# A change to a kernel

A Trainium2 kernel in raw Bass for eight cores. Each change is traced through the code before it is run; then its result is given, and at the end why.

## The inputs

From the reference program:

~~~python
kernel_name = 'mk_macaron_d1_jaxref_r2_fcdcc5'
_drawn_inputs = setup_inputs
def setup_inputs(seed: int=0):
    np.random.seed(seed)
    _w = jnp.asarray
    def _L0_attn_setup():
        import jax, jax.numpy as jnp
        import numpy as np
        import math
        B, T, D, H = (2, 1024, 512, 16)
        DH = D // H
        def _rope_tensor(t, dh):
            pos = jnp.arange(t, dtype=jnp.float32)
            angles = pos[:, None] / 10000.0 ** (jnp.arange(0, dh, 2, dtype=jnp.float32) / dh)
            rope = jnp.stack([jnp.cos(angles), jnp.sin(angles)], axis=-1).reshape(t, dh)
            return rope
        def _rotate(x):
            return jnp.stack([-x[..., 1::2], x[..., 0::2]], axis=-1).reshape(x.shape)
        key = jax.random.key(seed)
        k1, k2, k3 = jax.random.split(key, 3)
        x = jax.random.normal(k1, (B, T, D), dtype=jnp.float32)
        Wqkv = jax.random.normal(k2, (3 * D, D), dtype=jnp.float32) * 0.02
        bqkv = jnp.zeros((3 * D,), dtype=jnp.float32)
        Wproj = jax.random.normal(k3, (D, D), dtype=jnp.float32) * 0.02
        bproj = jnp.zeros((D,), dtype=jnp.float32)
        return {'x': x, 'Wqkv': Wqkv, 'bqkv': bqkv, 'Wproj': Wproj, 'bproj': bproj}
    _L0_attn_in = _L0_attn_setup()
    def _L0_ffn_setup():
        import jax, jax.numpy as jnp
        import numpy as np
        D_MODEL = 512
        M = 64
        INNER = 16
        key = jax.random.key(seed)
        ks = jax.random.split(key, 9)
        def init(k, shape, fan_in):
            bound = 1.0 / np.sqrt(fan_in)
            return jax.random.uniform(k, shape, jnp.float32, -bound, bound)
        x = jax.random.normal(ks[0], (16, 2048, D_MODEL), dtype=jnp.float32)
        Win = init(ks[1], (D_MODEL, M), D_MODEL)
        bin_ = init(ks[2], (M,), D_MODEL)
        W1 = init(ks[3], (M, INNER), 1)
        b1 = init(ks[4], (M, INNER), 1)
        W2 = init(ks[5], (M, INNER), INNER)
        b2 = init(ks[6], (M,), INNER)
        Wout = init(ks[7], (M, D_MODEL), M)
        bout = init(ks[8], (D_MODEL,), M)
        return {'x': x, 'Win': Win, 'bin_': bin_, 'W1': W1, 'b1': b1, 'W2': W2, 'b2': b2, 'Wout': Wout, 'bout': bout}
    _L0_ffn_in = _L0_ffn_setup()
    _d = {'L0_attn_x': _L0_attn_in['x'], 'L0_attn_Wqkv': _L0_attn_in['Wqkv'], 'L0_attn_bqkv': _L0_attn_in['bqkv'], 'L0_attn_Wproj': _L0_attn_in['Wproj'], 'L0_attn_bproj': _L0_attn_in['bproj'], 'L0_ffn_Win': _L0_ffn_in['Win'], 'L0_ffn_bin_': _L0_ffn_in['bin_'], 'L0_ffn_W1': _L0_ffn_in['W1'], 'L0_ffn_b1': _L0_ffn_in['b1'], 'L0_ffn_W2': _L0_ffn_in['W2'], 'L0_ffn_b2': _L0_ffn_in['b2'], 'L0_ffn_Wout': _L0_ffn_in['Wout'], 'L0_ffn_bout': _L0_ffn_in['bout']}
    _x0 = _d['L0_attn_x']
    _d['L0_attn_x'] = jax.random.normal(jax.random.fold_in(jax.random.key(seed), 1), (4, 2048, 512), dtype=_x0.dtype)
    del _x0
    return _d
def setup_inputs(seed=0):
    import zlib
    import numpy as np
    out = dict(_drawn_inputs(seed))
    spreads = {'L0_attn_bqkv': (0.0, 0.1), 'L0_attn_bproj': (0.0, 0.1)}
    factors = {'L0_ffn_bin_': 8.0}
    for name, (base, spread) in spreads.items():
        noise = np.random.default_rng([zlib.crc32(name.encode()), seed]).standard_normal(out[name].shape)
        drawn = base * np.exp(spread * noise) if base else spread * noise
        out[name] = jnp.asarray(drawn.astype(out[name].dtype))
    for name, factor in factors.items():
        out[name] = (out[name] * factor).astype(out[name].dtype)
    return out
~~~

## The kernel

This version passes the check below. Parts that the changes do not touch are left out, as marked.

~~~python
from contextlib import ExitStack
import numpy as np
import concourse.bass as bass
from concourse import mybir
F32 = mybir.dt.float32
F32R = mybir.dt.float32r
BF16 = mybir.dt.bfloat16
ALU = mybir.AluOpType
ACT = mybir.ActivationFunctionType
AX_X = mybir.AxisListType.X
P = 128
B, S, D, H = 4, 2048, 512, 16
DH = D // H
CORES = 8
PARTNERS = CORES // B
M, INNER = 64, 16
KC = D // P
GT = 4
GTOK = GT * P
OWN = S // PARTNERS
KG = S // GTOK
QG = OWN // GTOK
HG = 4
NHG = H // HG
NE = M * INNER // P
# ... lines 26 to 32 left out
TURNED = [(j, half) for j in range(GT) for half in range(2) if half == 1 or j in OWN_TILES]
HALVES = len(TURNED)
TURNED_THROUGH = [sum(x[0] <= j for x in TURNED) for j in range(GT)]
TURNED_SLOTS, PARTS_SLOTS = 2, 2
MULS_THROUGH = [2 * n for n in TURNED_THROUGH]
T_USES = [("turn", n, kc) for n in range(2) for kc in range(KC)]
F_USES = [("s",)] + [("hidden", j) for j in range(NE)] + [("inner",)] + [("ffn", j) for j in range(GT)]
Q_USES = [("qkv", j, n) for j in range(GT) for n in range(2) if n > 0 or j in OWN_TILES] + [
    ("qkv", j, 2) for j in range(GT)]
WISH = (6, 6, 0, 6, 0)
class FirstClock:
# ... lines 44 to 49 left out
        self.done = {}
# ... lines 51 to 53 left out
    def bank(self, kind):
        return {"turn": "t", "qkv": "q", "turn_qk": "r"}.get(kind, "f")
    def needs(self, g, x):
        kind, *n = x
        at = {"s": [(g, *T_USES[KC - 1])], "hidden": [(g, "s")], "inner": [(g, "hidden", NE - 1)],
              "ffn": [(g, "inner"), (g - 1, "stats", 1)],
              "qkv": [(g, *T_USES[-1])]}.get(kind, [])
        if kind == "stats":
            at = [(g, "ffn", GT - 1)] if n == [1] else [(g - 2, "norm", 1)]
        elif kind == "norm":
            at = [(g, "stats", *n), (g - 1, "turn", n[0], KC - 1)]
        elif kind == "turn":
            at = [(g, "norm", n[0]), (g - 1, *(Q_USES[-1] if n[0] == 1 else F_USES[0]))]
        elif kind == "qkv" and n[1] < 2:
            at = at + [(g - 1, "rope", n[0])]
        elif kind == "rope":
            at = [(g, "qkv", n[0], 1)]
        elif kind == "turn_qk":
            at = [(g, "rope", TURNED[n[0]][0])]
        ready = max([self.done.get(y, 1e9) for y in at if y[0] >= 0], default=0.0)
# ... lines 74 to 79 left out
    def take(self, g, x):
# ... lines 81 to 99 left out
def first_steps():
# ... lines 101 to 110 left out
    while any(streams):
# ... lines 112 to 114 left out
        clock.take(*x)
        out.append(x)
    return out
def norms_and_projections(nc, sem, small, ps, w, x_in_all, x_mid, q_t, k_t, v_all):
    steps = first_steps()
    turns = [(g, *x) for g, x in steps if x[0] == "turn"]
    turn_at = {x: n for n, x in enumerate(turns)}
# ... lines 122 to 125 left out
    stats, mean_var, var_eps, std, rstd = (small[n] for n in ("stats", "mean_var", "var_eps", "std", "rstd"))
    with ExitStack() as ctx:
        def sb(n, shape, dt=F32):
            return ctx.enter_context(nc.sbuf_tensor("f_" + n, shape, dt))
        hid = sb("hid", [P, NE, GTOK])
        inner = sb("inner", [P, GTOK])
# ... lines 132 to 138 stand in the diff
        rope = sb("rope", [P, 2, GT, 2, 2, DH])
        masks32 = sb("masks32", [P, 2, PARTNERS * P])
        qkv = sb("qkv", [P, GT, 3 * D])
        stage = qkv
        turned_in = sb("turned_in", [P, TURNED_SLOTS, 2 * D])
        products = sb("products", [P, 2, 2 * D])
        qk_parts = sb("qk_parts", [P, PARTS_SLOTS, 2, GTOK], F32R)
        sel32 = products[:, 0, :].rearrange("p (e q) -> p e q", e=NE)
        win32 = products[:, 1, 0:KC * P].rearrange("p (k m) -> p k m", k=KC)
        ps_t, ps_f, ps_q, ps_r = (ps[:, 2 * n:2 * n + 2, :] for n in range(4))
# ... lines 149 to 182 left out
        def sync_part(sp, load_first_operands):
# ... lines 184 to 200 left out
            for dst, src in loads:
                sp.dma_start(dst, src).then_inc(weights_in, 16)
# ... lines 203 to 210 left out
            def store_qk(g, some):
                for h in some:
                    tile, half = TURNED[h]
                    at_tokens = bass.ds(GTOK * g + P * tile if half else P * (GT * g + tile) // PARTNERS, P)
                    sp.wait_ge(r_free, g * HALVES + (R_BANKS + h + 1))
                    for part in range(2):
                        dst = (k_t if half else q_t)[:, part, :, at_tokens]
                        sp.dma_start(dst.rearrange("h p s -> p h s"),
                                     qk_parts[:, h % PARTS_SLOTS, part, :].bitcast(F32).rearrange(
                                         "p (h s) -> p h s", h=NHG)).then_inc(qk_out[h % PARTS_SLOTS], 16)
            def store_v(g):
                sp.wait_ge(q_free, g * len(q_uses) + (Q_BANKS + len(q_uses)))
                sp.dma_start(v_all[tokens(g), :].rearrange("(j p) d -> p j d", p=P),
                             qkv[:, :, 2 * D:3 * D]).then_inc(v_out, 16)
# ... lines 225 to 229 left out
            def reload_x(g):
                half, slot = slot_of(g)
                if g + 2 < KG:
                    sp.wait_ge(x_out[slot], half * 16 + 16)
                    sp.wait_ge(xn_done[1], g * GT + GT)
                    load_x(g + 2, slot)
            def store_x(g):
                _, slot = slot_of(g)
                wait_f_taken(sp, g, ("ffn", GT - 1))
                rows = bass.ds(g * GTOK // PARTNERS, GTOK // PARTNERS)
# ... lines 240 to 254 left out
        def gpsimd_part(pool):
            def rotate(g, j):
                half, slot = slot_of(g)
                if j == 0:
                    pool.wait_ge(rope_in[slot], half * 16 + 16)
                    pool.wait_ge(sel_set, 1)
                pool.wait_ge(q_free, g * len(q_uses) + (Q_BANKS + q_uses.index(("qkv", j, 1)) + 1))
                pool.wait_ge(rope_done, g * GT + (1 + j))
                for n in range(0 if j in OWN_TILES else 1, 2):
                    src = qkv[:, j, n * D:n * D + D].rearrange("p (h t i) -> p h t i", h=H, t=2)
                    for m in range(2):
                        table = rope[:, slot, j, n, m, :].rearrange("p (t i) -> p t i", t=2).unsqueeze(1)
                        dst = products[:, m, n * D:n * D + D].rearrange("p (h t i) -> p h t i", h=H, t=2)
                        pool.tensor_tensor(dst, src if m == 0 else src[:, :, ::-1, :],
                                           table.broadcast_to([P, H, 2, DH // 2]), ALU.mult).then_inc(rope_mul, 1)
# ... lines 270 to 281 left out
        def tensor_part(pe, beside):
# ... lines 283 to 287 left out
            def turn(g, n, kc):
# ... lines 289 to 292 left out
                for j in range(GT):
                    mm = pe.transpose(ps_t[:, use % 2, P * j:P * j + P], xn[:, n, j, P * kc:P * kc + P], ident[:, :])
                mm.then_inc(t_done, 1)
            def inputs(g):
# ... lines 297 to 300 left out
                for kc in range(KC):
                    for w_part, x_part in SPLITS:
                        mm = pe.matmul(ps_f[:, use % 2, :], win[:, w_part, kc, :], xt[:, 0, x_part, kc, :],
                                       start=kc == 0 and (w_part, x_part) == SPLITS[0],
                                       stop=kc == KC - 1 and (w_part, x_part) == SPLITS[-1])
                mm.then_inc(f_done, 1)
# ... lines 307 to 314 left out
            def inner_out(g):
                use = f_uses.index(("inner",))
                wait_f_taken(pe, g, ("hidden", NE - 1))
                pe.wait_ge(weights_in, 16 * N_LOADS)
                wait_f_bank(pe, g, use)
                for j in range(NE):
                    lane = slice(DH * (j % 4), DH * (j % 4) + DH)
                    mm = pe.matmul(ps_f[lane, use % 2, :], w2[:, j, :], hid[:, j, :], start=j < 4, stop=j >= NE - 4)
                mm.then_inc(f_done, 1)
# ... lines 324 to 330 left out
            def project(g, j, n):
# ... lines 332 to 342 left out
                mm.then_inc(q_done, 1)
            def turn_heads(g, h):
# ... lines 345 to 348 left out
                for hg in range(NHG):
                    mm = pe.transpose(ps_r[:, h % 2, P * hg:P * hg + P],
                                      turned_in[:, tile % TURNED_SLOTS, D * half + P * hg:D * half + P * hg + P],
                                      ident[:, :])
                mm.then_inc(r_done, 1)
# ... lines 354 to 359 left out
        def scalar_part(act, beside):
# ... lines 361 to 363 left out
            def feed_forward_weights():
                act.wait_ge(win_in, 32)
                act.copy(win[:, 0, :, :], win32[:, :, :]).then_inc(win_high, 1)
                act.wait_ge(sel_in, 16)
                act.copy(sel[:, :, :], sel32[:, :, :]).then_inc(sel_set, 1)
            def masks():
                act.wait_ge(masks_in, 16)
                act.copy(ident_bf[:, :], ident[:, :]).then_inc(masks_set, 1)
                act.copy(masks_bf[:, :, :], masks32[:, :, :]).then_inc(masks_set, 1)
# ... lines 373 to 375 left out
            def turn(g, n, kc):
                use = turn_at[g, "turn", n, kc]
                act.wait_ge(t_done, T_DONE_CREDIT + use + 1)
                if kc == 0:
                    if n == 0:
                        act.wait_ge(f_done, g * n_f + (F_DONE_CREDIT - n_f + f_uses.index(("s",)) + 1))
                    else:
                        act.wait_ge(q_done, g * len(q_uses) + Q_DONE_CREDIT)
                act.copy(xt[:, n, 0, kc, :], ps_t[:, use % 2, :]).then_inc(t_first, 1)
# ... lines 385 to 400 left out
            def turn_heads(g, h):
# ... lines 402 to 404 left out
                act.copy(qk_parts[:, slot, 0, :], ps_r[:, h % 2, :]).then_inc(r_first, 1)
# ... lines 406 to 415 left out
        def vector_part(dve, beside):
# ... lines 417 to 422 left out
            def statistics(g, n):
                half, slot = slot_of(g)
                def tick(m):
                    dve.wait_ge(ticks[n], g * NORM_TICKS + m)
                if n == 0 and g > 0:
                    dve.wait_ge(x_in[slot], (half + slot) * 16)
# ... lines 429 to 487 left out
            def rotate(g, j):
                dve.wait_ge(rope_mul, g * MULS_THROUGH[-1] + MULS_THROUGH[j])
                before = j - TURNED_SLOTS
                dve.wait_ge(r_done, g * HALVES + R_DONE_CREDIT + TURNED_THROUGH[before]
# ... lines 492 to 496 left out
            def turn_heads(g, h):
                parts = qk_parts[:, h % PARTS_SLOTS, :, :]
# ... lines 499 to 512 left out
        def normalised(eng):
            eng.wait_ge(t_free, T_BANKS + len(turns))
            for owner in f_free:
                eng.wait_ge(f_free[owner], SLOT_CREDIT + KG * f_per[owner])
            for slot in range(2):
                eng.wait_ge(x_out[slot], 16 * (KG // 2))
# ... lines 519 to 521 left out
        def values_stored(eng, groups):
            eng.wait_ge(v_out, V_OUT_CREDIT + 16 * groups)
        def rotated(eng):
            eng.wait_ge(rope_mul, KG * MULS_THROUGH[-1])
        def projected(eng):
            eng.wait_ge(q_free, Q_BANKS + KG * len(q_uses))
        def banks_free(eng):
            eng.wait_ge(q_free, Q_BANKS + KG * len(q_uses))
            eng.wait_ge(r_free, R_BANKS + KG * HALVES)
        def masks_ready(eng):
            eng.wait_ge(masks_set, 2)
        def stored(eng, groups=KG):
# ... lines 534 to 537 left out
        return {"steps": steps, "sync": sync_part, "gpsimd": gpsimd_part, "tensor": tensor_part, "scalar": scalar_part,
                "vector": vector_part, "projected": projected, "normalised": normalised, "rotated": rotated,
                "values_stored": values_stored, "heads_stored": heads_stored, "masks_ready": masks_ready,
                "banks_free": banks_free, "stored": stored}
M_BANKS, ST_BANKS = (0, 1, 2), (3, 4, 5)
Y_BANK, DEN_BANK = 6, 7
PROB_SLOTS, SUM_SLOTS = 4, 2
QUAD = 4
SUM_LAG = 2
ROWS_LAG = 7
# ... lines 548 to 554 stand in the diff
PAIRED = (0, P)
def first_query(g, t):
    return P * max(0, t // PARTNERS - GT * g)
def off_diagonal(g, t):
    return t // PARTNERS < GT * g
def tiles_of(g):
    return range(KEY_TILES * (g + 1))
def adder(hg, g):
    return "vector" if (hg, g) == UNITS[-1] else "gpsimd"
def pieces_of(hg):
    return [(r, r + FT) for r in range(0, GT, FT)] if hg == NHG - 1 else [(0, GT)]
# ... lines 566 to 575 left out
    for n, (hg, g) in enumerate(UNITS):
# ... lines 577 to 616 left out
def attention(nc, sem, steps, before, consts, ps, w, q_t, k_t, v_all, yt_all, memory):
# ... lines 618 to 626 left out
    tile_at = {x: n for n, x in enumerate(tiles)}
# ... lines 628 to 637 left out
    for x in steps:
# ... lines 639 to 642 left out
        elif x[0] == "take":
            sums_before[x] = n_sums
    q_sb, k_sb, v_sb, probs, sums, y_den = (memory[n] for n in ("q_sb", "k_sb", "v_sb", "probs", "sums", "y_den"))
    ident, ident_bf, masks_bf, ones = (consts[n] for n in ("ident", "ident_bf", "masks_bf", "ones"))
    chunk_max, halves, neg_parts = (consts[n] for n in ("chunk_max", "halves", "neg_parts"))
    ones_set = sem("ones_set")
    qk_in = [[sem("qk_in%d_%d" % (a, g)) for g in range(QG)] for a in range(2)]
    v_in = [[sem("v_in%d_%d" % (a, g)) for g in range(QG)] for a in range(2)]
    scored, max_free, rows_taken = sem("scored"), sem("max_free"), sem("rows_taken")
    negated, high_done, high_back, rows_ready = sem("negated"), sem("high_done"), sem("high_back"), sem("rows_ready")
    st_done, exp_done, sums_used = sem("st_done"), sem("exp_done"), sem("sums_used")
    adds_done = {engine: sem("adds_done_" + engine) for engine in ("gpsimd", "vector")}
    tile_used = sem("tile_used")
# ... lines 656 to 662 stand in the diff
        eng.wait_ge(adds_done[adder(hg, g)], nth[adder(hg, g), hg, g, t])
    def add_through(x):
        some = next(s for s in sum_groups(x[1]) if x[2] in s)
        return x[0], x[1], max(x[2], some[1])
    def main_done(eng, hg):
        last = (hg, QG - 1, tiles_of(QG - 1)[-1])
        eng.wait_ge(st_done, nth["st", *last, HG - 1])
        eng.wait_ge(tile_used, tile_at[last] + 1)
    def divided(g, first):
        return [x[2:] for x in steps if x[:2] == ("divide", NHG - 1)].index((g, first)) + 1
    def max_banks_free(eng):
        eng.wait_ge(max_free, count["chunk"])
        eng.wait_ge(rows_taken, count["rows"])
    def y_stored(eng, hg, g):
        n = unit_at[hg, g]
# ... lines 678 to 708 stand in the diff
            sp.dma_start(yt_all[g, hg, :, :], y_den[:, n % 2, 0, :]).then_inc(y_out[n % 2], 16)
        for hg, g in UNITS:
            if g == QG - 1 and hg + 2 < NHG:
                main_done(sp, hg)
                for half in range(QG):
                    load_qk(sp, hg + 2, half)
                    load_v(sp, hg + 2, half)
            if hg < NHG - 1:
# ... lines 717 to 731 stand in the diff
        first = group_of[x]
        some = next(s for s in sum_groups(g) if t in s)
        c0 = first_query(g, t)
        out = sums[:, slot_of_group[first], :, c0:]
        if t == some[1]:
            n = groups.index(first)
            if n >= SUM_SLOTS:
                eng.wait_ge(sums_used, n - SUM_SLOTS + 1)
            source = probs[:, tile_at[hg, g, t - 1] % PROB_SLOTS, :, c0:]
        else:
            wait_adds(eng, hg, g, t - 1)
            source = out
        eng.wait_ge(exp_done, nth["st", hg, g, t, HG - 1])
        eng.tensor_tensor(out, source, probs[:, tile_at[x] % PROB_SLOTS, :, c0:], ALU.add)\
           .then_inc(adds_done[adder(hg, g)], 1)
    def divide(eng, hg, g, first):
# ... lines 748 to 751 left out
        eng.tensor_tensor(y, y, y_den[:, n % 2, 1, P * first:P * end], ALU.mult)\
           .then_inc(last_y_done if hg == NHG - 1 else y_done, 1)
    def wait_max_bank(pe, n):
        if n >= len(M_BANKS):
            user = top_kind[n - len(M_BANKS)]
            pe.wait_ge(max_free if user[0] == "chunk" else rows_taken, nth[user])
    def chunk(pe, hg, g, h, r, c):
        n, a = nth["top", hg, g, h, r, c] - 1, hg % 2
        if h == 0 and r == 0 and c == 0:
            operand_wait(pe, hg, g)
        if n == 0:
            before["normalised"](pe)
            before["masks_ready"](pe)
# ... lines 765 to 773 stand in the diff
        mm.then_inc(scored, 1)
    def rows(pe, hg, g, h):
        n = nth["top", hg, g, h] - 1
        wait_max_bank(pe, n)
        pe.wait_ge(rows_ready, nth["low", hg, g, h])
        for r in range(GT):
            mm = pe.transpose(ps[0:ONES_ROWS, M_BANKS[n % len(M_BANKS)], P * r:P * r + P],
                              neg_parts[:, row_slot[hg, g, h], r, :], ident[:, :])
        mm.then_inc(scored, 1)
    def scores_t(pe, hg, g, t, h):
        n, a = nth["st", hg, g, t, h] - 1, hg % 2
        if n == 0:
            before["banks_free"](pe)
        if t == 0 and h == 0 and (hg, g) in ROWS_SET:
            pe.wait_ge(ones_set, ROWS_SET[hg, g])
        if t == 0:
            pe.wait_ge(rows_taken, nth["rows", hg, g, h])
        if n >= len(ST_BANKS):
# ... lines 792 to 798 stand in the diff
            mm = pe.matmul(out[:, c0:c0 + P], ident_bf[:, :], masks_bf[:, 1, P * partner:P * partner + P],
                           start=False, stop=True)
        mm.then_inc(st_done, 1)
    def products(pe, hg, g, t):
        x, a = (hg, g, t), hg % 2
        if t == 0:
            for half in range(g + 1):
                pe.wait_ge(v_in[a][half], (hg // 2 + 1) * 16)
            if unit_at[hg, g] > 0:
                of = UNITS[unit_at[hg, g] - 1]
                pe.wait_ge(y_taken, nth["take", *of])
        pe.wait_ge(exp_done, nth["st", hg, g, t, HG - 1])
# ... lines 811 to 817 stand in the diff
    def denominators(pe, kind, hg, g, t):
        x = (hg, g, t)
        c0 = first_query(g, t)
        if kind == "sum":
            some = next(s for s in sum_groups(g) if t in s)
            wait_adds(pe, hg, g, some[-1])
            source = sums[:, slot_of_group[x], :, :]
        else:
            source = probs[:, tile_at[x] % PROB_SLOTS, :, :]
        step = (kind, hg, g, t)
        for h in range(HG):
            mm = pe.matmul(ps[DH * h:DH * h + DH, DEN_BANK, c0:GTOK], ones[:, :], source[:, h, c0:GTOK],
                           start=step == den_first[hg, g], stop=step == den_last[hg, g])
        mm.then_inc(sums_used if kind == "sum" else tile_used, 1)
    def tensor_step(pe, kind, *x):
        if kind == "chunk":
            chunk(pe, *x)
        elif kind == "rows":
            rows(pe, *x)
# ... lines 837 to 839 left out
            products(pe, *x)
        elif kind in ("sum", "den"):
            denominators(pe, kind, *x)
    def scalar_step(act, kind, *x):
        if kind == "rows":
# ... lines 845 to 851 stand in the diff
            n, tile = nth["st", hg, g, t, h] - 1, tile_at[hg, g, t]
            if h == 0 and tile >= PROB_SLOTS:
                earlier = tiles[tile - PROB_SLOTS]
                act.wait_ge(tile_used, tile - PROB_SLOTS + 1)
                if earlier in group_of:
                    wait_adds(act, *add_through(earlier))
            c0 = first_query(g, t)
            if n == 0:
                before["projected"](act)
                before["rotated"](act)
            act.wait_ge(st_done, n + 1)
            act.activation(probs[:, tile % PROB_SLOTS, h, c0:GTOK], ps[:, ST_BANKS[n % len(ST_BANKS)], c0:GTOK], ACT.Exp)\
               .then_inc(exp_done, 1)
        elif kind == "take":
            hg, g = x
            n = unit_at[x]
            act.wait_ge(tile_used, tile_at[hg, g, tiles_of(g)[-1]] + 1)
# ... lines 869 to 872 left out
            act.copy(y_den[:, n % 2, 1, :], ps[:, DEN_BANK, :]).then_inc(y_taken, 1)
    def vector_step(dve, kind, *x):
# ... lines 875 to 904 left out
        elif kind == "invert":
            hg, g, r = x
            n = unit_at[hg, g]
            if r == 0:
                dve.wait_ge(y_taken, nth["take", hg, g])
# ... lines 910 to 919 left out
EARLY_FROM = GT // FT
FINAL_STAT_TICKS = 2 * FT + 1
ROWS_OF, TURNED_OF = (0, 0, 0, 1), (0, 1, 0, 2)
# ... lines 923 to 931 left out
def final_steps(f):
    out = [("last_split", f)] + [("proj", f, j) for j in range(FT)]
    out += [("stats", f), ("norm", f)] + [("turn", f, kc) for kc in range(KC)] + [("inputs", f)]
    out += [("hidden", f, j) for j in range(NE)] + [("inner", f)] + [("out", f, j) for j in range(FT)]
    return out
LOAD_AT, BESIDE_AT, BESIDE_PACE = (KG - 1, "qkv", 0, 1), (KG - 1, "turn_qk", 0), 0.7
LEAD, PACE, SLACK = 64, 1.02, 0.1
class Clock:
# ... lines 940 to 945 stand in the diff
        self.max_banks = [0.0] * len(M_BANKS)
        self.st_banks = [0.0] * len(ST_BANKS)
        self.slots = [0.0] * PROB_SLOTS
        self.sum_slots = [0.0] * SUM_SLOTS
        self.final_banks, self.final_uses = {}, {}
        self.tops = self.sts = self.tiles = self.groups = 0
        self.slot_of = {}
    def hold(self, engine, ready, time):
        start = max(self.now[engine], ready)
        self.now[engine] = start + time
        return start + time + self.HOP
    def final_bank(self, x):
        banks = final_banks(x)
        return banks[self.final_uses.get(banks, 0) % len(banks)]
    def at(self, *step):
        return self.done.get(step, 0.0)
    def ready(self, x):
        kind = x[0]
# ... lines 964 to 970 stand in the diff
        if kind == "last_split":
            return self.done.get(("divide", NHG - 1, x[1] // EARLY_FROM, FT * (x[1] % EARLY_FROM)), 1e9)
        if kind == "norm":
            if x[1] >= EARLY_FROM and ("take", *UNITS[-1]) not in self.done:
                return 1e9
            n = had_before(ROWS_OF, x[1])
            return self.at("stats", x[1]) if n is None or ("turn", n, KC - 1) in self.done else 1e9
        if kind == "stats":
            return self.at("proj", x[1], FT - 1)
        if kind == "rows":
            return max(self.max_banks[self.tops % len(M_BANKS)], self.at("low", *x[1:]))
# ... lines 982 to 988 stand in the diff
            if t == 0:
                ready = max(ready, self.now["act"] if UNITS.index((hg, g)) else 0.0)
            return ready
        if kind == "sum":
            some = next(s for s in sum_groups(x[2]) if x[3] in s)
            return self.at("add", x[1], x[2], some[-1])
        if kind == "den":
            return 0.0
        if kind in FINAL_TENSOR_TIME:
            ready = self.final_banks.get(self.final_bank(x), 0.0)
            f = x[1]
            if kind == "early":
                needs = [("split", f // EARLY_FROM, NHG - 2), ("bias", f)]
# ... lines 1002 to 1017 left out
            ready = max([ready] + [self.done.get(y, 1e9) for y in needs])
            return ready
        return None
    def take(self, x):
        kind = x[0]
        done = None
        if kind == "chunk":
            width = chunk_width(*x[2:3], *x[4:6])
# ... lines 1026 to 1032 left out
        elif kind == "rows":
            n = self.tops % len(M_BANKS)
            ready = self.ready(x)
# ... lines 1036 to 1038 left out
        elif kind == "st":
            hg, g, t, h = x[1:]
            width = GTOK - first_query(g, t)
            n = self.sts % len(ST_BANKS)
            ready = self.ready(x)
# ... lines 1044 to 1049 left out
        elif kind == "add":
# ... lines 1051 to 1056 left out
            ready = max(self.at("st", hg, g, t, HG - 1), self.sum_slots[self.done["slot", hg, g, some[0]]])
# ... lines 1058 to 1084 left out
        elif kind == "last_split":
            f = x[1]
            ready = self.at("divide", NHG - 1, f // EARLY_FROM, FT * (f % EARLY_FROM))
# ... lines 1088 to 1090 left out
        elif kind == "stats":
            done = self.hold("dve", self.at("proj", x[1], FT - 1), 1.8)
        elif kind == "norm":
            done = self.hold("dve", self.hold("act", self.at("stats", x[1]), 0.3), 1.9)
        elif kind in FINAL_TENSOR_TIME:
            bank = self.final_bank(x)
            ready = self.ready(x)
            banks = final_banks(x)
            self.final_uses[banks] = self.final_uses.get(banks, 0) + 1
            pe = self.hold("pe", ready, FINAL_TENSOR_TIME[kind])
            if kind in ("turn", "inputs"):
                done = self.hold("dve", self.hold("act", pe, 0.27), 0.33)
            else:
                done = self.hold("act" if kind in ("hidden", "inner") else "dve", pe, 0.35 if kind == "hidden" else 0.6)
            self.final_banks[bank] = done
        self.done[x] = done
    def ready_for_bank(self, x):
        return self.max_banks[(self.tops - 1) % len(M_BANKS)]
# ... lines 1109 to 1115 stand in the diff
    for f in range(FG):
        if f % EARLY_FROM == 0:
            streams["early"] += [("split", f // EARLY_FROM, hg) for hg in range(NHG - 1)]
        streams["early"] += [("bias", f)] + [("early", f, j) for j in range(FT) if f >= EARLY_FROM]
        streams[finals[f]] = final_steps(f)
    n_chunks = sum(x[0] == "chunk" for x in streams["top"])
    whole = sum(tensor_time(x) for x in main)
    out, done, chunks = [], 0.0, 0
    def emit(name):
        nonlocal done, chunks
        x = streams[name].pop(0)
        clock.take(x)
        out.append(x)
        done += tensor_time(x)
        chunks += x[0] == "chunk"
    def open_to(name):
# ... lines 1132 to 1139 left out
        ready = clock.ready(x)
        return -1.0 if ready is None else ready if ready < 1e8 else None
    while any(streams.values()):
        ready = {n: r for n in streams if (r := open_to(n)) is not None}
# ... lines 1144 to 1152 left out
def beside_first(first, steps):
    at = next(n for n, (g, x) in enumerate(first) if (g, *x) == BESIDE_AT)
# ... lines 1155 to 1161 left out
def projection_and_last(nc, sem, att, steps, consts, ps, w, x_mid, yt_all, y_den, memory, out):
# ... lines 1163 to 1172 left out
    bank_of, before = {}, {}
# ... lines 1174 to 1178 left out
        before[x] = last_in.get(bank_of[x])
# ... lines 1180 to 1188 left out
    y_in = [[sem("l_y_in%d_%d" % (n, hg)) for hg in range(NHG - 1)] for n in range(QG)]
    x_in = [sem("l_x_in%d" % n) for n in range(QG)]
# ... lines 1191 to 1215 left out
    def sync_part(sp):
# ... lines 1217 to 1228 left out
        sp.wait_ge(stored, QG * GT * 16)
# ... lines 1230 to 1249 left out
    def tensor_step(pe, kind, *x):
# ... lines 1251 to 1261 left out
        bank = ps[:, bank_of[step], :]
        if kind in ("early", "proj"):
# ... lines 1264 to 1266 left out
            for hg in some:
# ... lines 1268 to 1271 left out
                for y_part, w_part in SPLITS:
                    mm = pe.matmul(bank[:, :], (y_high, y_low)[y_part][n][:, hg, P * tile:P * tile + P],
                                   w_proj[:, w_part, hg, :], start=hg == some[0] and (y_part, w_part) == SPLITS[0],
                                   stop=hg == some[-1] and (y_part, w_part) == SPLITS[-1])
        elif kind == "turn":
# ... lines 1277 to 1279 left out
            for j in range(FT):
                mm = pe.transpose(bank[:, P * j:P * j + P], xn[ROWS_OF[f]][:, j, P * kc:P * kc + P], ident[:, :])
        elif kind == "inputs":
            taken_from(pe, ("turn", f, KC - 1))
            for kc in range(KC):
                for w_part, x_part in SPLITS:
                    mm = pe.matmul(bank[:, 0:FTOK], win[:, w_part, kc, :], xt[TURNED_OF[f]][:, x_part, kc, :],
                                   start=kc == 0 and (w_part, x_part) == SPLITS[0],
                                   stop=kc == KC - 1 and (w_part, x_part) == SPLITS[-1])
        elif kind == "hidden":
# ... lines 1290 to 1292 left out
            mm = pe.matmul(bank[:, 0:FTOK], sel[:, j, :], s_parts[TURNED_OF[f]][:, :], start=True, stop=True)
        elif kind == "inner":
            taken_from(pe, ("hidden", f, NE - 1))
            for j in range(NE):
                lane = slice(DH * (j % 4), DH * (j % 4) + DH)
                mm = pe.matmul(ps[lane, bank_of[step], 0:FTOK], w2[:, j, :], hid[ROWS_OF[f]][:, j, :], start=j < 4,
                               stop=j >= NE - 4)
        elif kind == "out":
# ... lines 1301 to 1303 left out
            mm = pe.matmul(bank[:, :], inner[TURNED_OF[f]][:, P * j:P * j + P], w_out[:, :], start=True, stop=True)
        mm.then_inc(used, 1)
    def scalar_step(act, kind, *x):
        step = (kind, *x)
        if kind == "w_proj":
            kc, = x
            act.wait_ge(w_in, 32)
            act.copy(w_proj[:, 0, kc, :], w_stage[:, kc, :]).then_inc(w_high, 1)
        elif kind == "split":
            n, hg = x
            act.wait_ge(y_in[n][hg], 16)
            act.copy(y_high[n][:, hg, :], y_low[n][:, hg, :].bitcast(F32)).then_inc(split_high, 1)
        elif kind == "last_split":
# ... lines 1317 to 1319 left out
            act.copy(y_high[n][:, NHG - 1, columns(f)],
                     y_den[:, att["unit_at"][NHG - 1, n] % 2, 0, columns(f)]).then_inc(last_split_high, 1)
# ... lines 1322 to 1327 left out
        elif kind == "turn":
# ... lines 1329 to 1335 left out
            act.copy(xt[TURNED_OF[f]][:, 0, kc, :], ps[:, bank_of[step], 0:FTOK]).then_inc(turned_high, 1)
# ... lines 1337 to 1357 left out
    def vector_step(dve, kind, *x):
# ... lines 1359 to 1373 left out
        elif kind == "last_split":
            some = columns(f)
            dve.wait_ge(last_split_high, nth["last_split", f])
            dve.tensor_tensor(y_low[n][:, NHG - 1, some], y_den[:, att["unit_at"][NHG - 1, n] % 2, 0, some],
                              y_high[n][:, NHG - 1, some].bitcast(F32), ALU.subtract).then_inc(last_split_low, 1)
# ... lines 1379 to 1424 left out
def macaron_block(nc, x, w, out):
    x_mid = nc.dram_tensor("x_mid", (OWN, D), F32).ap()
    q_t = nc.dram_tensor("q_t", (NHG, 2, P, OWN), F32).ap()
    k_t = nc.dram_tensor("k_t", (NHG, 2, P, S), F32).ap()
    v_all = nc.dram_tensor("v_all", (S, D), F32).ap()
    yt_all = nc.dram_tensor("yt_all", (QG, NHG, P, GTOK), F32).ap()
    with ExitStack() as ctx:
        def sem(name):
            return ctx.enter_context(nc.semaphore(name))
        def tensors(stack, **shapes):
            return {n: stack.enter_context(nc.sbuf_tensor("s_" + n, shape, dt)) for n, (shape, dt) in shapes.items()}
        consts = tensors(
            ctx, ident=([P, P], F32), sel=([P, NE, P], F32R), win=([P, 2, KC, P], F32R), b_in=([P, 1], F32),
            w1=([P, NE], F32), b1=([P, NE], F32), w2=([P, NE, DH], F32), b2=([P, 1], F32), w_out=([P, D], F32),
            stats=([P, 2, GT, 6], F32), mean_var=([P, 2, GT, 2], F32), var_eps=([P, 2, GT], F32), std=([P, 2, GT], F32),
            rstd=([P, 2, 4, GT], F32), ident_bf=([P, P], BF16), masks_bf=([P, 2, PARTNERS * P], BF16),
            ones=([P, DH], F32), chunk_max=([P, 2, GT, KG], F32),
# ... lines 1442 to 1454 stand in the diff
            with ExitStack() as stage:
                late |= tensors(stage, w_stage=([P, KC, D], F32))
            late |= tensors(part, y_low1=([P, NHG, GTOK], F32R))
        with ExitStack() as part:
            late |= tensors(part, y_high0=([P, NHG, GTOK], F32R), y_low0=([P, NHG, GTOK], F32R), x0=([P, GT, D], F32),
                            x1=([P, GT, D], F32), y_high1=([P, NHG, GTOK], F32R), xn0=([P, FT, D], F32),
                            xt0=([P, 2, KC, FTOK], F32R), s_parts0=([P, FTOK], F32R), inner0=([P, FTOK], F32),
                            s_parts1=([P, FTOK], F32R), inner1=([P, FTOK], F32), xn1=([P, FT, D], F32),
                            xt2=([P, 2, KC, FTOK], F32R), s_parts2=([P, FTOK], F32R), inner2=([P, FTOK], F32),
                            hid1=([P, NE, FTOK], F32))
        with ExitStack() as part:
            late |= tensors(part, hid0=([P, NE, FTOK], F32), xt1=([P, 2, KC, FTOK], F32R))
# ... lines 1467 to 1469 left out
        att = attention(nc, sem, steps, first, consts, ps, w, q_t, k_t, v_all, yt_all, memory)
        last = projection_and_last(nc, sem, att, steps, consts, ps, w, x_mid, yt_all, memory["y_den"], late, out)
# ... lines 1472 to 1538 left out
        np.arange(0, DH, 2, dtype=np.float32) / np.float32(DH))
# ... lines 1540 to 1546 left out
def kernel(L0_attn_x, L0_attn_Wqkv, L0_attn_bqkv, L0_attn_Wproj, L0_attn_bproj, L0_ffn_Win, L0_ffn_bin_, L0_ffn_W1,
# ... lines 1548 to 1559 left out
    for m in range(M):
        row = INNER * (m % 8)
# ... lines 1562 to 1577 left out
    for core in range(CORES):
        batch, part = divmod(core, PARTNERS)
# ... lines 1580 to 1586 left out
    parts = np.stack([np.asarray(r["out"]) for r in result.results]).reshape(B, PARTNERS, OWN, D)
    return parts.swapaxes(1, 2).reshape(B, S, D)
~~~

## The check

Each version is built for the chip and then run in the instruction-level simulator with its race detector on. The run must end, and the outputs must be finite and agree with the reference within bounds. A version can fail by a data race, a semaphore race, a deadlock, NaN or inf, wrong values, a read of memory that it has not written, or a refusal by the build. The simulator fills memory that was never written with NaN and refuses most reads of bytes that still belong to an earlier tile.

## Change 1, to the kernel above

~~~diff
--- before.py
+++ after.py
@@ -132,7 +132,7 @@
         s_parts = sb("s_parts", [P, GTOK], F32R)
         xn = sb("xn", [P, 2, GT, D])
         x_sb = sb("x_sb", [P, 2, GT, D])
-        assert HG * (S + OWN) <= (NE + 2) * GTOK + 4 * GT * D
+        assert 2 * HG * (S + OWN) // QG + KEY_TILES * P <= (NE + 2) * GTOK + 4 * GT * D
         w_mm = sb("w_mm", [P, 2, KC, 3 * D], F32R)
         xt = sb("xt", [P, 2, 2, KC, GTOK], F32R)
         bias = sb("bias", [P, 3 * D])
@@ -548,7 +548,7 @@
 ONES_ROWS = 2
 Q_ROWS = 3 * DH + ONES_ROWS
 KEY_TILES = PARTNERS * GT
-UNITS = [(hg, g) for hg in range(NHG) for g in range(QG)]
+UNITS = [(hg, g) for g in range(QG) for hg in range(2)] + [(hg, g) for hg in range(2, NHG) for g in range(QG)]
 FT = 2
 FTOK = FT * P
 FG = OWN // FTOK
@@ -656,7 +656,7 @@
     y_taken, inverted = sem("y_taken"), sem("inverted")
     y_done, last_y_done = sem("y_done"), sem("last_y_done")
     y_out = [sem("y_out0"), sem("y_out1")]
-    ROWS_SET = {(0, 0): 2, (0, 1): 3, (1, 0): 4}
+    ROWS_SET = {u: 2 + n for n, u in enumerate(UNITS) if u[0] < 2}
     def operand_wait(eng, hg, g):
         eng.wait_ge(qk_in[hg % 2][g], (hg // 2 + 1) * 6 * 16)
     def wait_adds(eng, hg, g, t):
@@ -678,31 +678,30 @@
         eng.wait_ge(y_out[n % 2], 16 * (n // 2 + 1))
     def load_qk(sp, hg, g):
         a = hg % 2
-        for tile, source, parts, n_tok in ((k_sb[a], k_t, (0, 1, 0), S // QG), (q_sb[a], q_t, (0, 0, 1), GTOK)):
+        for tile, source, parts, n_tok in ((k_sb[a][g], k_t, (0, 1, 0), S // QG), (q_sb[a][g], q_t, (0, 0, 1), GTOK)):
             for n, part in enumerate(parts):
                 src = source[hg, part, :, bass.ds(g * n_tok, n_tok)]
-                sp.dma_start(tile[DH * n:DH * n + DH, :, g * n_tok:g * n_tok + n_tok].bitcast(F32),
+                sp.dma_start(tile[DH * n:DH * n + DH, :, :].bitcast(F32),
                              src.rearrange("(h d) s -> d h s", h=HG)).then_inc(qk_in[a][g], 16)
     def load_v(sp, hg, g):
         a, n_tok = hg % 2, S // QG
         src = v_all[bass.ds(g * n_tok, n_tok), hg * P:hg * P + P]
-        sp.dma_start(v_sb[a][:, g * KEY_TILES:(g + 1) * KEY_TILES, :],
-                     src.rearrange("(j p) c -> p j c", p=P)).then_inc(v_in[a][g], 16)
+        sp.dma_start(v_sb[a][g][:, :, :], src.rearrange("(j p) c -> p j c", p=P)).then_inc(v_in[a][g], 16)
     def load_first_operands(sp):
         before["normalised"](sp)
         before["heads_stored"](sp, KG // QG)
         load_qk(sp, 0, 0)
+        load_qk(sp, 1, 0)
+        before["values_stored"](sp, KG // QG)
+        load_v(sp, 0, 0)
     def sync_part(sp, load_last_weights):
         before["projected"](sp)
-        before["values_stored"](sp, KG // QG)
-        load_v(sp, 0, 0)
+        load_v(sp, 1, 0)
         before["stored"](sp)
-        load_qk(sp, 0, 1)
-        load_v(sp, 0, 1)
+        for hg in range(2):
+            load_qk(sp, hg, 1)
+            load_v(sp, hg, 1)
         load_last_weights(sp)
-        for g in range(QG):
-            load_qk(sp, 1, g)
-            load_v(sp, 1, g)
         def store(hg, g):
             n = unit_at[hg, g]
             sp.wait_ge(y_done, n + 1)
@@ -717,15 +716,12 @@
                 store(hg, g)
     def gpsimd_start(pool):
         pool.memset(ones[:, :], 1.0).then_inc(ones_set, 1)
-        before["normalised"](pool)
         for g in range(QG):
-            pool.wait_ge(ones_set, 1 + g)
-            keys = slice(g * S // QG, (g + 1) * S // QG)
-            pool.memset(k_sb[0][3 * DH:Q_ROWS, :, keys].bitcast(F32), 1.0).then_inc(ones_set, 1)
-        before["projected"](pool)
-        pool.wait_ge(ones_set, 1 + QG)
-        pool.memset(k_sb[1][3 * DH:Q_ROWS, :, :].bitcast(F32), 1.0).then_inc(ones_set, 1)
-        pool.wait_ge(ones_set, 2 + QG)
+            before["normalised" if g == 0 else "projected"](pool)
+            for a in range(2):
+                pool.wait_ge(ones_set, 1 + 2 * g + a)
+                pool.memset(k_sb[a][g][3 * DH:Q_ROWS, :, :].bitcast(F32), 1.0).then_inc(ones_set, 1)
+        pool.wait_ge(ones_set, 1 + 2 * QG)
         before["stored"](pool)
     def add(eng, hg, g, t):
         x = (hg, g, t)
@@ -765,9 +761,9 @@
         wait_max_bank(pe, n)
         width, diagonal = chunk_width(g, r, c), c == chunks_of(g, r) - 1
         bank = ps[:, M_BANKS[n % len(M_BANKS)], :]
-        row = GTOK * g + P * r
-        mm = pe.matmul(bank[:, 0:width], q_sb[a][0:3 * DH, h, row:row + P],
-                       k_sb[a][0:3 * DH, h, GTOK * c:GTOK * c + width], start=True, stop=not diagonal)
+        keys = GTOK * (c % (KEY_TILES // GT))
+        mm = pe.matmul(bank[:, 0:width], q_sb[a][g][0:3 * DH, h, P * r:P * r + P],
+                       k_sb[a][c * GT // KEY_TILES][0:3 * DH, h, keys:keys + width], start=True, stop=not diagonal)
         if diagonal:
             mm = pe.matmul(bank[:, width - PARTNERS * P:width], ident_bf[:, :], masks_bf[:, 0, :],
                            start=False, stop=True)
@@ -792,7 +788,8 @@
             pe.wait_ge(exp_done, n - len(ST_BANKS) + 1)
         c0, diagonal = first_query(g, t), not off_diagonal(g, t)
         out = ps[:, ST_BANKS[n % len(ST_BANKS)], :]
-        mm = pe.matmul(out[:, c0:GTOK], k_sb[a][:, h, P * t:P * t + P], q_sb[a][:, h, GTOK * g + c0:GTOK * g + GTOK],
+        half, keys = t // KEY_TILES, P * (t % KEY_TILES)
+        mm = pe.matmul(out[:, c0:GTOK], k_sb[a][half][:, h, keys:keys + P], q_sb[a][g][:, h, c0:GTOK],
                        start=True, stop=not diagonal)
         if diagonal:
             partner = t % PARTNERS
@@ -811,7 +808,7 @@
         c0 = first_query(g, t)
         for h in range(HG):
             lane = slice(DH * h, DH * h + DH)
-            mm = pe.matmul(ps[lane, Y_BANK, c0:GTOK], v_sb[a][:, t, lane], probs[:, tile_at[x] % PROB_SLOTS, h, c0:GTOK],
+            mm = pe.matmul(ps[lane, Y_BANK, c0:GTOK], v_sb[a][t // KEY_TILES][:, t % KEY_TILES, lane], probs[:, tile_at[x] % PROB_SLOTS, h, c0:GTOK],
                            start=t == 0, stop=t == tiles_of(g)[-1])
         if x in group_of:
             mm.then_inc(tile_used, 1)
@@ -845,7 +842,7 @@
             hg, g, h = x
             n = nth["top", hg, g, h] - 1
             act.wait_ge(scored, n + 1)
-            act.copy(q_sb[hg % 2][3 * DH:Q_ROWS, h, GTOK * g:GTOK * g + GTOK],
+            act.copy(q_sb[hg % 2][g][3 * DH:Q_ROWS, h, :],
                      ps[0:ONES_ROWS, M_BANKS[n % len(M_BANKS)], :]).then_inc(rows_taken, 1)
         elif kind == "st":
             hg, g, t, h = x
@@ -940,6 +937,8 @@
     LOADED = 12.0
     RELOADED = 10.0
     HOP = 0.25
+    FREED = 22.0
+    LANDED = {(0, 1): 42.0, (1, 1): 56.0}
     def __init__(self):
         self.now = dict.fromkeys(("pe", "act", "dve", "pool"), 0.0)
         self.done = {}
@@ -964,7 +963,7 @@
         if kind == "split":
             return self.done.get(("take", NHG - 2, QG - 1), 1e9) + self.RELOADED
         if kind == "chunk":
-            ready = self.max_banks[self.tops % len(M_BANKS)]
+            ready = max(self.max_banks[self.tops % len(M_BANKS)], self.LANDED.get(x[1:3], 0.0))
             if x[1] >= 2:
                 ready = max(ready, self.done.get(("take", x[1] - 2, QG - 1), 1e9) + self.LOADED)
             return ready
@@ -982,7 +981,7 @@
         if kind == "st":
             hg, g, t, h = x[1:]
             ready = self.st_banks[self.sts % len(ST_BANKS)]
-            return max(ready, self.done.get(("rows", hg, g, h), 1e9)) if t == 0 else ready
+            return max(ready, self.done.get(("rows", hg, g, h), 1e9), self.FREED) if t == 0 else ready
         if kind == "pv":
             hg, g, t = x[1:]
             ready = self.at("st", hg, g, t, HG - 1)
@@ -1109,7 +1108,7 @@
 def all_steps():
     clock = Clock()
     main = main_steps()
-    at = main.index(("take", 0, 0)) + 1
+    at = main.index(("take", 0, 1)) + 1
     main[at:at] = [("w_proj", kc) for kc in range(KC)]
     finals = ["final%d" % f for f in range(FG)]
     streams = {"top": max_steps(), "main": main, "early": []}
@@ -1442,13 +1441,19 @@
             halves=([P, 2, GT, 2], F32), neg_parts=([P, 2, GT, ONES_ROWS], F32))
         ps = ctx.enter_context(nc.psum_tensor("ps", [P, 8, GTOK], F32))
         first = norms_and_projections(nc, sem, consts, ps, w, x, x_mid, q_t, k_t, v_all)
+        kept = ctx.enter_context(ExitStack())
         with ExitStack() as part:
-            memory = {"q_sb": [], "k_sb": [], "v_sb": []}
-            for a in range(2):
-                t = tensors(part, **{"k%d" % a: ([Q_ROWS, HG, S], F32R), "q%d" % a: ([Q_ROWS, HG, OWN], F32R),
-                                     "v%d" % a: ([P, S // P, P], F32)})
-                for n in "kqv":
-                    memory[n + "_sb"].append(t[n + "%d" % a])
+            memory = {"q_sb": [[], []], "k_sb": [[], []], "v_sb": [[], []]}
+            for g, a in ((0, 1), (0, 0), (1, 0), (1, 1)):
+                if (g, a) == (1, 1):
+                    memory["v_sb"][1] += tensors(part, v10=([P, KEY_TILES, P], F32)).values()
+                stack = kept if (g, a) == (0, 1) else part
+                t = tensors(stack, **{"k%d%d" % (a, g): ([Q_ROWS, HG, S // QG], F32R),
+                                      "q%d%d" % (a, g): ([Q_ROWS, HG, GTOK], F32R)})
+                for n in "kq":
+                    memory[n + "_sb"][a].append(t["%s%d%d" % (n, a, g)])
+                if (g, a) != (0, 1):
+                    memory["v_sb"][a] += tensors(part, **{"v%d%d" % (a, g): ([P, KEY_TILES, P], F32)}).values()
             memory |= tensors(part, probs=([P, PROB_SLOTS, HG, GTOK], F32), sums=([P, SUM_SLOTS, HG, GTOK], F32),
                               y_den=([P, 2, 2, GTOK], F32))
             late = tensors(part, w_proj=([P, 2, KC, D], F32R), bias=([P, D], F32))
~~~

### Trace

1. The diff, hunk by hunk.
 - The size assert takes a new left side.
 - `UNITS` becomes (0,0),(1,0),(0,1),(1,1),(2,0),(2,1),(3,0),(3,1).
 - `ROWS_SET` is derived from `UNITS`.
 - `load_qk` and `load_v` index `[a][g]`. `load_first_operands` and `sync_part` reorder loads.
 - `gpsimd_start` makes four memsets of the k halves under `ones_set`.
 - `chunk`, `scores_t`, `products` and the `rows` copy use split tensors.
 - `Clock` gains `FREED` and `LANDED`. `w_proj` moves behind `("take", 0, 1)`.
 - Allocation: k, q and v become halves, and k10 and q10 go on a stack `kept`.

2. Assert: 2·4·(2048+1024)//2 + 8·128 = 12288 + 1024 = 13312. The right side is 10·512 + 4·4·512 = 13312. Equality holds, so the build goes on.

3. New map, in fp32 words from the base of this region. k10 0–4096 and q10 4096–6144 are on `kept`. Then k00 6144–10240, q00 –12288, v00 –13312, k01 –17408, q01 –19456, v01 –20480, v10 –21504, k11 –25600, q11 –27648, v11 –28672. The old total was 2·(8192+4096+2048) = 28672, so `probs`, `sums` and `y_den` stay where they were and the space does not grow.

4. First-phase map: hid 0–4096, inner –4608, s_parts –5120, xn –9216, x_sb –13312, w_mm –25600, xt –33792. Which early load lands on live bytes? k10, q10, k00, q00 and v00 end at exactly 13312. `normalised` waits for every `t_free`, for `f_free` of all KG groups, and for `x_out[slot]` at 32. Those cover the reads of xn, hid, inner and s_parts and the stores from x_sb. v00 formerly waited for `projected`; its new bytes are x_sb only, so `normalised` suffices.

5. v10 lies in w_mm. `load_v(sp, 1, 0)` follows `before["projected"](sp)`, which needs `q_free` at its full count, so all projection matmuls have read w_mm. k01, q01, v01, k11, q11 and v11 are loaded behind `before["stored"](sp)`, which is later still on this queue. Closed.

6. Are the DRAM sources complete? `load_qk(sp, 1, 0)` reads k_t tokens 0–1023 and q_t 0–511. Groups 0 and 1 write those: own tile 4g+tile over PARTNERS gives 512 query tokens for two groups. `heads_stored(sp, 2)` stands before it. `load_v(sp, 0, 0)` follows `values_stored(sp, 2)`. `load_v(sp, 1, 0)` reads the same 1024 rows later on the same sequencer, so the earlier wait covers it. The Trainium skill's DMA page orders dependent DMAs only by a completion semaphore waited before issue, and that is present.

7. Can the added `values_stored` block sync for ever? It needs the value stores of groups 0 and 1. The load point is `LOAD_AT` = (3, qkv, 0, 1). The sync step placement is left out, but `heads_stored(2)` already requires groups 0 and 1 there, and `qkv` is a single buffer whose value columns group 2 rewrites. No printed line makes group 1's store depend on this point.

8. Ones rows. Memsets run k00, k10, k01, k11 and raise `ones_set` from 1 to 2, 3, 4, 5. The waits before them are 1+2g+a = 1, 2, 3, 4, and the last is 5. `ROWS_SET` gives (0,0):2, (1,0):3, (0,1):4, (1,1):5. Unit (0,1) reads k00 and k01, both set at 4; (1,1) reads k10 and k11, both set at 5. k01 and k11 lie in w_mm and are cleared after `projected`; k11 ends at exactly 25600, so xt is untouched. The loads write rows 0–95 only, and the memsets rows 96–97.

9. Index checks. `chunk`: c = 0..3 gives half c·4//8 = 0,0,1,1 and keys 0,512,0,512. `scores_t`: t = 0 gives half 0 key 0; t = 7 gives 896; t = 15 gives half 1, 896–1024. The query slice c0:512 equals the old 512g+c0 slice. `products` uses v half t//8, tile t%8. The row copy writes `q_sb[hg % 2][g]` whole, 512 columns, matching the bank.

10. List order: k_sb[1] receives k10, then k11. v_sb[1] receives v10 before the (1,1) tensors and v11 after. v_sb[0] receives v00, v01. Extending a list with dictionary values is valid. All are indexed [a][g] correctly.

11. Reuse with the new order. At (0,1) sync runs `main_done(sp, 0)`, after both hg 0 units, and loads hg 2 into the a = 0 tensors. At (1,1) it does the same for hg 3. Unit (1,0) uses a = 1 tensors, so nothing live is overwritten. Chunks of hg 2 are scheduled after `("take", 0, 1)`. Stores of units 0 and 1 are issued before `main_done(0)`, so a take that needs a free `y_den` slot does not wait behind it. Units 6 and 7 keep slots 0 and 1 for `last_split`.

12. Does `kept` put late tensors over live data? Base is now 6144. y_high0, y_low0, x0, x1, y_high1 take 10240 words, xn0 1024, xt0 2048, and the four small ones 1024: 14336, ending at 20480. That is exactly the a = 0 block 6144–20480, last used by hg 2, as the old range 0–14336 was. xn1 starts in v10, and xt2, s_parts2, inner2, hid1 reach 26112 in a = 1 bytes, as formerly. hid0 and xt1 keep their offset against y_high0 and y_low0. The guard lines are partly left out, but the owners they must wait for are unchanged.

13. Can steps beside the first phase lock? Units (0,0) and (1,0) have their operands loaded early. A chunk of (0,1) would need `stored`, yet `LANDED` holds it to 42 while the first `st` is allowed at 22. Lines of `beside_first` are left out; nothing printed puts a (0,1) chunk ahead of the remaining `turn_qk`. Constants in `ready` stay under 1e8, so the scheduler cannot stall on them.

14. `w_proj` waits `w_in` 32, and its loads now follow the second-half loads; its consumers come much later. The Trainium skill's SBUF page takes partitions from dim 0, and the new slices keep rows at 0, 32, 64 and 96 there.

15. No fault follows from the printed lines. The riskiest access is the early v00 and q10 load over first-phase buffers, closed by `before["normalised"](sp)` and the exact 13312-word fit. The residual risk is the unseen interleaving beside the first phase. The forecast is a pass.

Verdict before the run: it passes the check (chance of passing: 83 in 100).

### Result

The version passed the check. It also gave the right result on a Trainium2 chip.

## Why change 1 passed

A near version failed with a data race:

~~~text
RaceCondition: Single-core race (core 0)
WRITE(s_x1) without proper synchronization with prior op READ(s_k10) which is PE instruction #2333, but this WRITE is only synchronized with PE instructions through #2332. The current op is SDMA packets on HWDGE queue of SP (qSPDynamicHW) engines 0,1,2,3,4,5,6,7,8,9,10,11,12,13,14,15 (#154 on engine 0).
Prior Instruction I-3919 :  PE Matmult wait:S[exp_done]>=290 out=[dt.float32@ps_set+2048:[[4096, 128], [1, 512]]] in=[dt.float32r@s_q10_set:[[2048, 98], [1, 512]], dt.float32r@s_k10_set+128:[[4096, 98], [1, 128]]] start_tensor_calc=True stop_tensor_calc=False tile_size=(128, 128) tile_position=(0, 0) 
[cut]
~~~

From that version to this one:

~~~diff
--- before.py
+++ after.py
@@ -1442,15 +1442,17 @@
         ps = ctx.enter_context(nc.psum_tensor("ps", [P, 8, GTOK], F32))
         first = norms_and_projections(nc, sem, consts, ps, w, x, x_mid, q_t, k_t, v_all)
+        kept = ctx.enter_context(ExitStack())
         with ExitStack() as part:
             memory = {"q_sb": [[], []], "k_sb": [[], []], "v_sb": [[], []]}
-            for g in range(QG):
-                for a in range(2):
-                    t = tensors(part, **{"k%d%d" % (a, g): ([Q_ROWS, HG, S // QG], F32R),
-                                         "q%d%d" % (a, g): ([Q_ROWS, HG, GTOK], F32R)})
-                    for n in "kq":
-                        memory[n + "_sb"][a].append(t["%s%d%d" % (n, a, g)])
-                for a in range(2):
-                    t = tensors(part, **{"v%d%d" % (a, g): ([P, KEY_TILES, P], F32)})
-                    memory["v_sb"][a].append(t["v%d%d" % (a, g)])
+            for g, a in ((0, 1), (0, 0), (1, 0), (1, 1)):
+                if (g, a) == (1, 1):
+                    memory["v_sb"][1] += tensors(part, v10=([P, KEY_TILES, P], F32)).values()
+                stack = kept if (g, a) == (0, 1) else part
+                t = tensors(stack, **{"k%d%d" % (a, g): ([Q_ROWS, HG, S // QG], F32R),
+                                      "q%d%d" % (a, g): ([Q_ROWS, HG, GTOK], F32R)})
+                for n in "kq":
+                    memory[n + "_sb"][a].append(t["%s%d%d" % (n, a, g)])
+                if (g, a) != (0, 1):
+                    memory["v_sb"][a] += tensors(part, **{"v%d%d" % (a, g): ([P, KEY_TILES, P], F32)}).values()
             memory |= tensors(part, probs=([P, PROB_SLOTS, HG, GTOK], F32), sums=([P, SUM_SLOTS, HG, GTOK], F32),
                               y_den=([P, 2, 2, GTOK], F32))
~~~

The easiest break was the overlay of last-phase tensors on attention operands.

In the near version `part` began k00 (words 0–4096), q00 (–6144), k10 (–10240). The last phase reused the region from the same base: y_high0, y_low0, x0 at 2048 words each, then x1 at 6144–8192, on k10.

The message names WRITE(s_x1) from an SP DMA against PE #2333 reading s_k10. That matmul waits `exp_done` 290, so n = 292. With 32 and 64 scores per unit, it is (3, 0), t = 1, h = 0; bank 292 % 3 = 1 gives `ps_set+2048`. The load was synchronized only through PE #2332, while hg 3 still read k10.

Here `stack = kept if (g, a) == (0, 1) else part` removes k10 and q10 from reuse. The tensors y_high0 through inner1 take 6144–20480, exactly k00, q00, v00, k01, q01, v01, which hg 2 uses last. x1 lies at 12288–14336. The original layout, with whole tensors per `a`, protected it alike: k0, q0, v0 filled 0–14336.

The rule, from the message and the layout: a reused range must hold only tensors whose readers the load already waits for. The load's own wait is left out.

The trace in hindsight. The forecast was right. Step 12 decided it: the 14336 words ending at 20480 recount exactly, and so does 26112 for hid1.

Step 13 has two false phrases. The first is "Constants in `ready` stay under 1e8": `ready` also prints 1e9 as the default for steps not done. The added ones are 22.0, 42.0 and 56.0. The second is that units (0,0) and (1,0) "have their operands loaded early": that holds for their k and q and for v00, but v10 is loaded in `sync_part` behind `before["projected"](sp)`, as step 5 says.

Steps 7, 12 and 13 rested partly on left-out lines: the sync placement, the guards of the late loads and `beside_first`. The pass settles these for the simulator, and the stated chip run gave the right result. Step 15 named the early v00 and q10 load as riskiest; the near run points to x1 over k10, which step 12 had closed.

To carry over. When a change reorders or splits tensors whose space a later phase reuses, recompute which old tensor each late tensor covers, and check that the late load's wait covers that tensor's last reader.
